# A change to a kernel

A Trainium2 kernel in Tile for eight cores. Each change is traced through the code before it is run; then its result is given, and at the end why.

## The inputs

From the reference program:

~~~python
kernel_name = 'mk_adj_preln_d2_adj_r2_ba2aaf'
~~~

The reference program's inputs, by name, type and shape, before any split over the cores:

~~~text
x: bfloat16 [32, 256, 128]
adj: bfloat16 [32, 256, 256]
L0_gnn_W: bfloat16 [128, 128]
L0_gnn_a: bfloat16 [256, 1]
L1_gnn_w_se: bfloat16 [3, 128]
L1_gnn_b_se: bfloat16 [3]
L1_gnn_conv1_w: bfloat16 [128, 128, 1]
L1_gnn_bn1_g: bfloat16 [128]
L1_gnn_bn1_b: bfloat16 [128]
L1_gnn_bn1_m: bfloat16 [128]
L1_gnn_bn1_v: bfloat16 [128]
L1_gnn_conv2_w: bfloat16 [128, 128, 17]
L1_gnn_bn2_g: bfloat16 [128]
L1_gnn_bn2_b: bfloat16 [128]
L1_gnn_bn2_m: bfloat16 [128]
L1_gnn_bn2_v: bfloat16 [128]
L1_gnn_w_msg: bfloat16 [128, 128]
L1_gnn_b_msg: bfloat16 [128]
L1_gnn_w_ih: bfloat16 [384, 256]
L1_gnn_b_ih: bfloat16 [384]
L1_gnn_w_hh: bfloat16 [384, 128]
L1_gnn_b_hh: bfloat16 [384]
~~~

## The kernel

This version passes the check below. Lines that stand in the diff are not repeated here, as marked.

~~~python
import concourse.tile as tile
from concourse import bass, mybir
from concourse.libnrt import (
    TRN2_NUM_CORES_PER_NODE,
    PhysicalAddress,
    get_dma_mask_from_physical,
    logical_to_physical_core_id,
)
BF = mybir.dt.bfloat16
F32 = mybir.dt.float32
ALU = mybir.AluOpType
ACTF = mybir.ActivationFunctionType
PE = mybir.EngineType.PE
POOL = mybir.EngineType.Pool
# ... lines 15 to 21 stand in the diff
def kernel(tc: tile.TileContext, ins: dict, outs: list) -> None:
    nc = tc.nc
# ... lines 24 to 42 stand in the diff
        wih_sb = cp.tile([128, 3, 256], BF, name="wih_sb")
        whh_sb = cp.tile([128, 3, 128], BF, name="whh_sb")
        c2_sb = cp.tile([128, 128, 17], BF, name="c2_sb")
# ... lines 46 to 333 stand in the diff
~~~

## The check

Each version is built for the chip and then run in the instruction-level simulator with its race detector on. The run must end, and the outputs must be finite and agree with the reference within bounds. A version can fail by a data race, a semaphore race, a deadlock, NaN or inf, wrong values, a read of memory that it has not written, or a refusal by the build. The simulator fills memory that was never written with NaN and refuses most reads of bytes that still belong to an earlier tile. Tile gives a tile its slot at its first write; tiles of one tag take their slots in the order in which the code first writes them, while other ready work may be reordered; a deadlock over slots is found when the kernel is built. The race detector takes semaphore waits and drains, with what follows from them, as order. Queue order serves between TensorE's matmuls and transposes, except in the row-tile case below; on another engine it does not order a compute instruction's write after an earlier compute instruction's read, whatever the distance. It also counts as data races, when nothing orders them, two engines on one PSUM bank and 32-partition quadrant, reads included; two matmuls from different row tiles of one tiling mode into one bank and quadrant; and two Pool instructions in which different Q7 cores both read or both write the same 16 partitions, the cores being counted from each operand's start partition. A wait on an engine's compute instruction covers its earlier compute instructions. Most reads of SBUF or PSUM bytes last written under another tensor's name are refused, padding included.

## Change 1, to the kernel above

~~~diff
--- before.py
+++ after.py
@@ -15,7 +15,8 @@
 SP = mybir.EngineType.SP
 EPS = 1e-5
 CORES = 8
-HALVES = 2
+NB = 4
+ROOT2 = 2.0 ** 0.5
 def input_shard_spec():
     ax = ("core_a", "core_b", "hbm")
     return {"x": (ax, None, None), "adj": (ax, None, None)}
@@ -24,19 +25,22 @@
     out = outs[0]
     x_v = ins["x"].rearrange("b (p t) f -> p b t f", t=2)
     adj_v = ins["adj"].rearrange("b (p t) j -> p b t j", t=2)
-    out_v = out.rearrange("(r h b) (p t) f -> h p r b (t f)", r=CORES, h=HALVES, t=2)
+    out_v = out.rearrange("(r b) (p t) f -> b p r (t f)", r=CORES, t=2)
     V, S, G, T, Y = nc.vector, nc.scalar, nc.gpsimd, nc.tensor, nc.sync
     with (
         tc.sbuf_pool(name="const", bufs=1) as cp,
         tc.sbuf_pool(name="work", bufs=1) as wp,
         tc.psum_pool(name="ps", bufs=8) as pp,
     ):
-        def ps(name, shape=None, dt=F32):
-            if dt == F32:
-                return pp.tile([128, 512], F32, name=name, tag="bank")
-            return pp.tile([128, 1024], BF, name=name, tag="bank")
-        x_sb = cp.tile([128, 4, 2, 128], BF, name="x_sb")
-        adj_sb = cp.tile([128, 4, 2, 256], BF, name="adj_sb")
+        def ps(name, dt=F32):
+            return pp.tile([128, 512 if dt == F32 else 1024], dt, name=name, tag="bank")
+        def per_batch(shape, dt, name):
+            return [wp.tile(shape, dt, name=f"{name}{b}") for b in range(NB)]
+        recv = per_batch([128, CORES, 2, 128], BF, "recv")
+        cc_ctx = tc.collective(replica_groups=[list(range(CORES))], shared_outs=[r[:] for r in recv], sems=NB)
+        cc = cc_ctx.__enter__()
+        x_sb = per_batch([128, 2, 128], BF, "x_sb")
+        adj_sb = per_batch([128, 2, 256], BF, "adj_sb")
         w_sb = cp.tile([128, 128], BF, name="w_sb")
         c1_sb = cp.tile([128, 128], BF, name="c1_sb")
         wm_sb = cp.tile([128, 128], BF, name="wm_sb")
@@ -46,288 +50,336 @@
         vecs = cp.tile([32, 128], BF, name="vecs")
         bmsg = cp.tile([128, 128], BF, name="bmsg")
         bse = cp.tile([128, 3], BF, name="bse")
-        for h in range(2):
-            Y.dma_start(out=x_sb[:, 2 * h:2 * h + 2], in_=x_v[:, 2 * h:2 * h + 2])
-        for h in range(2):
-            Y.dma_start(out=adj_sb[:, 2 * h:2 * h + 2], in_=adj_v[:, 2 * h:2 * h + 2])
-        Y.dma_start(out=c2_sb[:], in_=ins["L1_gnn_conv2_w"][:, :, :])
-        Y.dma_start(out=whh_sb[:], in_=ins["L1_gnn_w_hh"].rearrange("(g o) i -> o g i", g=3))
-        G.memset(vecs[:], 0.0)
-        mhalf = cp.tile([128, 4], F32, name="mhalf")
-        G.memset(mhalf[:], -0.5)
         ident = cp.tile([128, 128], BF, name="ident")
         half_id = cp.tile([128, 128], BF, name="half_id")
         ones = cp.tile([128, 128], BF, name="ones")
+        mhalf = cp.tile([128, 4], F32, name="mhalf")
+        rows = {}
+        for nm, k in (("b_ih", 3), ("b_hh", 3), ("bn1_g", 1), ("bn1_b", 1), ("bn1_m", 1), ("bn1_v", 1),
+                      ("bn2_g", 1), ("bn2_b", 1), ("bn2_m", 1), ("bn2_v", 1), ("w_se", 3)):
+            rows[nm] = (sum(k for _, k in rows.values()), k)
+        def load_vec(q, nm):
+            r, k = rows[nm]
+            src = ins["L1_gnn_" + nm]
+            q.dma_start(out=vecs[r:r + k, :], in_=src[:, :] if nm == "w_se" else src.rearrange("(g i) -> g i", g=k))
+        G.memset(vecs[:], 0.0)
         G.memset(ones[:], 1.0)
         G.affine_select(out=ident[:], in_=ones[:], compare_op=ALU.is_equal, fill=0.0,
                         base=0, pattern=[[-1, 128]], channel_multiplier=1)
-        V.tensor_scalar(half_id[:], ident[:], 0.5, None, op0=ALU.mult)
-        row = 0
-        rows = {}
-        for nm, k in (("b_ih", 3), ("b_hh", 3), ("bn1_g", 1), ("bn1_b", 1), ("bn1_m", 1), ("bn1_v", 1),
-                      ("bn2_g", 1), ("bn2_b", 1), ("bn2_m", 1), ("bn2_v", 1), ("w_se", 3)):
-            src = ins["L1_gnn_" + nm]
-            src = src[:, :] if nm == "w_se" else src.rearrange("(g i) -> g i", g=k)
-            S.dma_start(out=vecs[row:row + k, :], in_=src)
-            rows[nm] = row
-            row += k
-        G.dma_start(out=w_sb[:], in_=ins["L0_gnn_W"][:, :])
-        G.dma_start(out=c1_sb[:], in_=ins["L1_gnn_conv1_w"].rearrange("o i k -> o (i k)"))
+        G.memset(mhalf[:], -0.5)
+        Y.dma_start(out=x_sb[0][:], in_=x_v[:, 0])
+        Y.dma_start(out=adj_sb[0][:], in_=adj_v[:, 0])
+        for b in range(1, NB):
+            Y.dma_start(out=x_sb[b][:], in_=x_v[:, b])
+            Y.dma_start(out=adj_sb[b][:], in_=adj_v[:, b])
+        Y.dma_start(out=w_sb[:], in_=ins["L0_gnn_W"][:, :])
+        Y.dma_start(out=c1_sb[:], in_=ins["L1_gnn_conv1_w"].rearrange("o i k -> o (i k)"))
+        Y.dma_start(out=wih_sb[:], in_=ins["L1_gnn_w_ih"].rearrange("(g o) i -> o g i", g=3))
+        Y.dma_start(out=whh_sb[:], in_=ins["L1_gnn_w_hh"].rearrange("(g o) i -> o g i", g=3))
+        for nm in ("bn2_g", "bn2_v", "bn2_m", "bn2_b", "bn1_g", "bn1_b"):
+            load_vec(S, nm)
+        S.dma_start(out=c2_sb[:], in_=ins["L1_gnn_conv2_w"][:, :, :])
+        for nm in ("bn1_m", "bn1_v", "w_se", "b_ih", "b_hh"):
+            load_vec(G, nm)
         G.dma_start(out=wm_sb[:], in_=ins["L1_gnn_w_msg"][:, :])
-        G.dma_start(out=wih_sb[:], in_=ins["L1_gnn_w_ih"].rearrange("(g o) i -> o g i", g=3))
         G.dma_start(out=bmsg[:], in_=ins["L1_gnn_b_msg"].rearrange("(u f) -> u f", u=1).to_broadcast([128, 128]))
         G.dma_start(out=bse[:], in_=ins["L1_gnn_b_se"].rearrange("(u f) -> u f", u=1).to_broadcast([128, 3]))
-        pv = ps("pv", dt=BF)
-        T.transpose(pv[:, 0:32], vecs[:, :], ident[0:32, 0:32])
+        V.tensor_scalar(half_id[:], ident[:], 0.5, None, op0=ALU.mult)
+        adjT = per_batch([128, 2, 256], BF, "adjT")
+        mskT = per_batch([128, 2, 256], BF, "mskT")
+        zbc = per_batch([128, 256], BF, "zbc")
+        rdeg = per_batch([128, 2], F32, "rdeg")
+        zt = per_batch([128, 2], F32, "zt")
+        h0 = per_batch([128, 2, 128], BF, "h0_")
+        x1 = per_batch([128, 2, 128], BF, "x1_")
+        h1p = per_batch([128, 2, 128], BF, "h1p")
+        h1T = per_batch([128, 256], BF, "h1T")
+        c1o = per_batch([128, 2, 136], BF, "c1o")
+        xcv = per_batch([128, 256], BF, "xcv")
+        uv = per_batch([128, 2, 160], BF, "uv")
+        uvT = per_batch([128, 2, 256], BF, "uvT")
+        msg = per_batch([128, 2, 128], BF, "msg")
+        aT = per_batch([128, 2, 256], BF, "aT")
+        nmp = per_batch([128, 256], BF, "nmp")
+        ot = per_batch([128, 2, 128], BF, "ot")
+        def stats(src, b, tag):
+            st = wp.tile([128, 2, 6], F32, name=f"st{tag}{b}")
+            mv = wp.tile([128, 2, 2], F32, name=f"mv{tag}{b}")
+            rs = wp.tile([128, 2], F32, name=f"rs{tag}{b}")
+            for t in range(2):
+                V.bn_stats(st[:, t, :], src[:, t, :])
+            for t in range(2):
+                V.bn_aggr(mv[:, t, :], st[:, t, :])
+            V.tensor_scalar(rs[:], mv[:, :, 1], EPS, None, op0=ALU.add)
+            G.tensor_tensor(rs[:], rs[:], mhalf[:, 0:2], op=ALU.pow)
+            return mv, rs
+        def adjacency(b):
+            pa = ps("pa", BF)
+            for s in range(2):
+                for t in range(2):
+                    o = (s * 2 + t) * 128
+                    T.transpose(pa[:, o:o + 128], adj_sb[b][:, t, s::2], ident[:])
+            at = adjT[b][:].rearrange("p a b -> p (a b)")
+            if b == 0:
+                V.tensor_copy(at, pa[:, 0:512])
+            else:
+                S.copy(at, pa[:, 0:512])
+            V.tensor_scalar(mskT[b][:], adjT[b][:], 0.0, None, op0=ALU.is_gt)
+            pz = ps("pz")
+            for s in range(2):
+                T.matmul(pz[:, 0:256], lhsT=ones[:], rhs=mskT[b][:, s, :], start=(s == 0), stop=(s == 1))
+            S.activation(zbc[b][:], pz[:, 0:256], ACTF.Relu, scale=-1.0, bias=1.0)
+            pd = ps("pd")
+            for t in range(2):
+                for s in range(2):
+                    T.matmul(pd[:, t:t + 1], lhsT=mskT[b][:, s, t * 128:(t + 1) * 128], rhs=ones[:, 0:1],
+                             start=(s == 0), stop=(s == 1))
+            V.tensor_scalar(zt[b][:], pd[:, 0:2], 0.0, 256.0, op0=ALU.is_equal, op1=ALU.mult)
+            V.tensor_tensor(zt[b][:], zt[b][:], pd[:, 0:2], op=ALU.add)
+            V.reciprocal(rdeg[b][:], zt[b][:])
+        def norm1(b):
+            mv, rs = stats(x_sb[b], b, "a")
+            nb = wp.tile([128, 2], F32, name=f"nb{b}")
+            V.scalar_tensor_tensor(nb[:], mv[:, :, 0], -1.0, rs[:], op0=ALU.mult, op1=ALU.mult)
+            for t in range(2):
+                S.activation(h0[b][:, t, :], x_sb[b][:, t, :], ACTF.Relu, scale=rs[:, t:t + 1], bias=nb[:, t:t + 1])
+        def attention(b):
+            pc = ps("pcs")
+            for s in range(2):
+                T.matmul(pc[:, 0:1], lhsT=h0[b][:, s, :], rhs=ones[:, 0:1], start=(s == 0), stop=(s == 1))
+            csum = wp.tile([128, 1], F32, name=f"csum{b}")
+            V.tensor_copy(csum[:], pc[:, 0:1])
+            pg = ps("pg")
+            for s in range(2):
+                T.matmul(pg[:, 0:256], lhsT=h0[b][:, s, :], rhs=mskT[b][:, s, :], start=(s == 0), stop=(s == 1))
+            gT = wp.tile([128, 256], BF, name=f"gT{b}")
+            V.scalar_tensor_tensor(gT[:], zbc[b][:], csum[:, 0:1], pg[:, 0:256], op0=ALU.mult, op1=ALU.add)
+            pu = ps("pu")
+            for t in range(2):
+                T.matmul(pu[:, t * 128:(t + 1) * 128], lhsT=gT[:, t * 128:(t + 1) * 128], rhs=w_sb[:],
+                         start=True, stop=True)
+            ex = wp.tile([128, 2, 128], BF, name=f"ex{b}")
+            for t in range(2):
+                S.activation(ex[:, t, :], pu[:, t * 128:(t + 1) * 128], ACTF.Exp, scale=rdeg[b][:, t:t + 1])
+            V.tensor_scalar(ex[:], ex[:], 1.0, -1.0, op0=ALU.min, op1=ALU.add)
+            for t in range(2):
+                V.scalar_tensor_tensor(x1[b][:, t, :], pu[:, t * 128:(t + 1) * 128], rdeg[b][:, t:t + 1],
+                                       ex[:, t, :], op0=ALU.mult, op1=ALU.max)
+            V.tensor_tensor(x1[b][:], x1[b][:], x_sb[b][:], op=ALU.add)
+        def norm2(b):
+            mv, rs = stats(x1[b], b, "b")
+            for t in range(2):
+                V.tensor_scalar(h1p[b][:, t, :], x1[b][:, t, :], mv[:, t, 0:1], rs[:, t:t + 1],
+                                op0=ALU.subtract, op1=ALU.mult)
+            pt = ps("pt", BF)
+            for t in range(2):
+                T.transpose(pt[:, t * 128:(t + 1) * 128], h1p[b][:, t, :], ident[:])
+            V.tensor_scalar(h1T[b][:], pt[:, 0:256], 0.0, None, op0=ALU.max)
+        def conv(b):
+            p1 = ps("p1")
+            T.matmul(p1[:, 0:256], lhsT=c1T, rhs=h1T[b][:], start=True, stop=True)
+            S.activation(c1o[b][:, :, 4:132], p1[:, 0:256].rearrange("p (a c) -> p a c", a=2), ACTF.Relu,
+                         scale=bn_s[:, 0:1], bias=bn_b[:, 0:1])
+            p2 = ps("p2")
+            p2v = p2[:, 0:256].rearrange("p (t q) -> p t q", t=2)
+            T.matmul(p2[:, 0:256], lhsT=ident[:], rhs=h1T[b][:], start=True, stop=False)
+            for k in range(17):
+                if k % 2 == 0:
+                    sh = 4 + (k - 8) // 2
+                    T.matmul(p2v, lhsT=c2T[:, k, :], rhs=c1o[b][:, :, sh:sh + 128], start=False, stop=(k == 16))
+                else:
+                    for t in range(2):
+                        sh = 4 + (t + k - 8 - (1 - t)) // 2
+                        T.matmul(p2v[:, t, :], lhsT=c2T[:, k, :], rhs=c1o[b][:, 1 - t, sh:sh + 128],
+                                 start=False, stop=False)
+            S.activation(xcv[b][:], p2[:, 0:256], ACTF.Relu, bias=bn_b[:, 1:2])
+        def similarity(b):
+            pS = ps("pS")
+            for t in range(2):
+                T.matmul(pS[:, t * 3:t * 3 + 3], lhsT=h1T[b][:, t * 128:(t + 1) * 128], rhs=wse_t[:],
+                         start=True, stop=True)
+            sv = uv[b][:, :, 0:64].rearrange("p t (u k) -> p t u k", u=2)[:, :, :, 0:3]
+            V.scalar_tensor_tensor(sv, pS[:, 0:6].rearrange("p (t u k) -> p t u k", t=2, u=1).to_broadcast([128, 2, 2, 3]),
+                                   ROOT2, bse2[:].rearrange("p (t u k) -> p t u k", t=1, u=1).to_broadcast([128, 2, 2, 3]),
+                                   op0=ALU.mult, op1=ALU.add)
+            sq3 = wp.tile([128, 2, 3], F32, name=f"sq3{b}")
+            nq = wp.tile([128, 2, 1], F32, name=f"nq{b}")
+            G.tensor_tensor(sq3[:], uv[b][:, :, 0:3], uv[b][:, :, 0:3], op=ALU.mult)
+            G.tensor_tensor(nq[:], sq3[:, :, 0:1], sq3[:, :, 1:2], op=ALU.add)
+            G.tensor_tensor(nq[:], nq[:], sq3[:, :, 2:3], op=ALU.add)
+            G.tensor_scalar(nq[:], nq[:], -0.5, None, op0=ALU.mult)
+            hi, lo = uv[b][:, :, 3:38:34], uv[b][:, :, 4:39:34]
+            nqb = nq[:].to_broadcast([128, 2, 2])
+            G.tensor_copy(hi, nqb)
+            G.tensor_tensor(lo, nqb, hi, op=ALU.subtract)
+            pT = ps("pT", BF)
+            for o in range(2):
+                for t in range(2):
+                    T.transpose(pT[:, (o * 2 + t) * 128:(o * 2 + t + 1) * 128], uv[b][:, t, o * 32:o * 32 + 128], ident[:])
+            V.tensor_copy(uvT[b][:].rearrange("p a b -> p (a b)"), pT[:, 0:512])
+            pm = ps("pm")
+            T.matmul(pm[:, 0:256], lhsT=ident[:], rhs=bmsg[:].rearrange("p (a f) -> p a f", a=1).to_broadcast([128, 2, 128]),
+                     start=True, stop=False)
+            for t in range(2):
+                T.matmul(pm[:, t * 128:(t + 1) * 128], lhsT=h1T[b][:, t * 128:(t + 1) * 128], rhs=wmT,
+                         start=False, stop=(t == 1))
+            S.activation(msg[b][:].rearrange("p a b -> p (a b)"), pm[:, 0:256], ACTF.Relu)
+            pe_ = ps("pe")
+            for s in range(2):
+                T.matmul(pe_[:, s * 256:(s + 1) * 256], lhsT=uvT[b][:, 0, s * 128:(s + 1) * 128], rhs=uvT[b][:, 1, :],
+                         start=True, stop=True)
+            S.activation(aT[b][:].rearrange("p a b -> p (a b)"), pe_[:], ACTF.Exp)
+            G.tensor_tensor(aT[b][:], aT[b][:], adjT[b][:], op=ALU.mult)
+            pn = ps("pn")
+            for s in range(2):
+                T.matmul(pn[:, 0:256], lhsT=msg[b][:, s, :], rhs=aT[b][:, s, :], start=(s == 0), stop=(s == 1))
+            S.copy(nmp[b][:], pn[:, 0:256])
+        def gates(b):
+            hT, xc, nm = h1T[b][:], xcv[b][:], nmp[b][:]
+            def gate(parts, name):
+                p = ps(name)
+                for i, (w, r) in enumerate(parts):
+                    T.matmul(p[:, 0:256], lhsT=w, rhs=r, start=(i == 0), stop=(i == len(parts) - 1))
+                return p[:, 0:256]
+            def buf(name):
+                return wp.tile([128, 256], BF, name=f"{name}{b}")
+            pr = gate([(whT[:, 0, :], hT), (wihT(0, 1), nm), (wihT(0, 0), xc)], "pr")
+            rt = buf("rt")
+            S.activation(rt[:], pr, ACTF.Tanh, scale=0.5, bias=brz[:, 0:1])
+            V.tensor_scalar(rt[:], rt[:], 1.0, None, op0=ALU.add)
+            pgn = gate([(whT[:, 2, :], hT)], "pgn")
+            q = buf("q")
+            V.scalar_tensor_tensor(q[:], pgn, bhn[:, 0:1], rt[:], op0=ALU.add, op1=ALU.mult)
+            pin = gate([(wihT(2, 1), nm), (wihT(2, 0), xc), (ident[:], q[:])], "pin")
+            pz2 = gate([(whT[:, 1, :], hT), (wihT(1, 1), nm), (wihT(1, 0), xc)], "pz2")
+            zz = buf("zz")
+            S.activation(zz[:], pz2, ACTF.Tanh, scale=0.5, bias=brz[:, 1:2])
+            nn = buf("nn")
+            S.activation(nn[:], pin, ACTF.Tanh, bias=b_in)
+            dd = buf("dd")
+            V.tensor_tensor(dd[:], hT, nn[:], op=ALU.subtract)
+            V.scalar_tensor_tensor(dd[:], zz[:], 1.0, dd[:], op0=ALU.add, op1=ALU.mult)
+            po = ps("po")
+            for t in range(2):
+                sl = slice(t * 128, (t + 1) * 128)
+                T.matmul(po[:, sl], lhsT=nn[:, sl], rhs=ident[:], start=True, stop=False)
+                T.matmul(po[:, sl], lhsT=dd[:, sl], rhs=half_id[:], start=False, stop=True)
+            V.tensor_tensor(ot[b][:].rearrange("p a b -> p (a b)"), po[:, 0:256],
+                            x1[b][:].rearrange("p a b -> p (a b)"), op=ALU.add)
+        started = []
+        def send(batches):
+            for arm in tc.SwitchCoreId([POOL, SP], n=2 * TRN2_NUM_CORES_PER_NODE):
+                me = arm.logical % CORES
+                base = arm.logical - me
+                phys = [logical_to_physical_core_id(base + r, arm.node_id_4, trn_type="TRN2") for r in range(CORES)]
+                masks = [get_dma_mask_from_physical(phys[r], phys[0]) for r in range(CORES)]
+                to = PhysicalAddress.from_phys(phys[0], node_id=arm.node_id_4)
+                if me:
+                    for b in batches:
+                        cc.remote_dma(recv[b][:, me], ot[b][:], remote_sem=cc.sems[b], pid=to.pnc,
+                                      routing_id=to.rid, dma_engine_mask=masks[me])
+                    continue
+                if not started:
+                    cc.wait_entry_barrier(synchronizes=[r[:] for r in recv])
+                for b in batches:
+                    Y.dma_start(out=out_v[b, :, 0], in_=ot[b][:].rearrange("p t f -> p (t f)"))
+                for b in batches:
+                    cc.wait_inc(cc.sems[b], sum(m.bit_count() for m in masks[1:]), acquire=[recv[b][:]])
+                    Y.dma_start(out=out_v[b, :, 1:], in_=recv[b][:, 1:].rearrange("p r t f -> p r (t f)"))
+            started.append(1)
         cols = cp.tile([128, 32], F32, name="cols")
-        V.tensor_copy(cols[:], pv[:, 0:32])
         wse_t = cp.tile([128, 3], BF, name="wse_t")
-        r0 = rows["w_se"]
-        V.tensor_copy(wse_t[:], cols[:, r0:r0 + 3])
-        g0 = rows["bn1_g"]
-        def bn(k):
-            return cols[:, g0 + k:g0 + k + 5:4]
         bn_s = cp.tile([128, 2], F32, name="bn_s")
         bn_t = cp.tile([128, 2], F32, name="bn_t")
         bn_b = cp.tile([128, 2], F32, name="bn_b")
-        V.tensor_scalar(bn_s[:], bn(3), EPS, None, op0=ALU.add)
-        G.tensor_tensor(bn_s[:], bn_s[:], mhalf[:, 0:2], op=ALU.pow)
-        V.tensor_tensor(bn_s[:], bn_s[:], bn(0), op=ALU.mult)
-        V.tensor_tensor(bn_t[:], bn_s[:], bn(2), op=ALU.mult)
-        V.tensor_tensor(bn_b[:], bn(1), bn_t[:], op=ALU.subtract)
         brz = cp.tile([128, 2], F32, name="brz")
         bhn = cp.tile([128, 1], F32, name="bhn")
-        ri, rh = rows["b_ih"], rows["b_hh"]
-        V.tensor_tensor(brz[:], cols[:, ri:ri + 2], cols[:, rh:rh + 2], op=ALU.add)
-        V.tensor_scalar(brz[:], brz[:], 0.5, None, op0=ALU.mult)
-        V.tensor_scalar(bhn[:], cols[:, rh + 2:rh + 3], 0.5, None, op0=ALU.mult)
-        b_in = cols[:, ri + 2:ri + 3]
+        bse2 = cp.tile([128, 3], F32, name="bse2")
         wT = cp.tile([128, 8, 128], BF, name="wT")
         whT = cp.tile([128, 3, 128], BF, name="whT")
         c2s = cp.tile([128, 128, 17], BF, name="c2s")
         c2T = cp.tile([128, 17, 128], BF, name="c2T")
-        pw = ps("pw", dt=BF)
-        T.transpose(pw[:, 0:128], c1_sb[:], ident[:])
-        T.transpose(pw[:, 128:256], wm_sb[:], ident[:])
-        for g in range(3):
-            for c in range(2):
-                k = 2 + g * 2 + c
-                T.transpose(pw[:, k * 128:(k + 1) * 128], wih_sb[:, g, c * 128:(c + 1) * 128], ident[:])
-        S.copy(wT[:].rearrange("p a b -> p (a b)"), pw[:])
         c1T, wmT = wT[:, 0, :], wT[:, 1, :]
+        ri, rh = rows["b_ih"][0], rows["b_hh"][0]
+        b_in = cols[:, ri + 2:ri + 3]
         def wihT(g, c):
             return wT[:, 2 + g * 2 + c, :]
-        ph = ps("ph")
-        for g in range(3):
-            T.matmul(ph[:, g * 128:(g + 1) * 128], lhsT=whh_sb[:, g, :], rhs=(half_id if g == 2 else ident)[:],
-                     start=True, stop=True)
-        S.copy(whT[:].rearrange("p a b -> p (a b)"), ph[:, 0:384])
-        V.tensor_scalar(c2s[:], c2_sb[:], bn_s[:, 1:2], None, op0=ALU.mult)
-        for q in range(3):
-            n = 8 if q < 2 else 1
-            pc = ps("pc", dt=BF)
-            for k in range(n):
-                T.transpose(pc[:, k * 128:(k + 1) * 128], c2s[:, :, q * 8 + k], ident[:])
-            S.copy(c2T[:, q * 8:q * 8 + n, :].rearrange("p a b -> p (a b)"), pc[:, 0:n * 128])
-        adjT = [wp.tile([128, 2, 2, 256], BF, name=f"adjT{h}") for h in range(2)]
-        mskT = [wp.tile([128, 2, 2, 256], BF, name=f"mskT{h}") for h in range(2)]
-        zbc = [wp.tile([128, 2, 256], BF, name=f"zbc{h}") for h in range(2)]
-        rdeg = [wp.tile([128, 4], F32, name=f"rdeg{h}") for h in range(2)]
-        zt = [wp.tile([128, 4], F32, name=f"zt{h}") for h in range(2)]
-        h0 = [wp.tile([128, 4, 128], BF, name=f"h0_{h}") for h in range(2)]
-        x1 = [wp.tile([128, 4, 128], F32, name=f"x1_{h}") for h in range(2)]
-        h1p = [wp.tile([128, 4, 128], BF, name=f"h1p_{h}") for h in range(2)]
-        h1T = [wp.tile([128, 4, 128], BF, name=f"h1T_{h}") for h in range(2)]
-        c1o = [wp.tile([128, 2, 2, 136], BF, name=f"c1o_{h}") for h in range(2)]
-        xcv = [wp.tile([128, 4, 128], BF, name=f"xcv_{h}") for h in range(2)]
-        uv = [wp.tile([128, 2, 2, 2, 32], BF, name=f"uv_{h}") for h in range(2)]
-        for h in range(2):
-            G.memset(c1o[h][:], 0.0)
-            G.memset(uv[h][:], 0.0)
-            for b in range(2):
-                G.memset(uv[h][:, :, 0, b, 5:7], 1.0)
-                G.memset(uv[h][:, :, 1, b, 3:5], 1.0)
-        ot = [wp.tile([128, 4, 128], BF, name=f"ot_{h}") for h in range(2)]
-        recv = [wp.tile([128, CORES, 4, 128], BF, name=f"recv_{h}") for h in range(2)]
-        def layernorm(src, h, dst, tag):
-            st = wp.tile([128, 4, 6], F32, name=f"st{tag}{h}")
-            mv = wp.tile([128, 4, 2], F32, name=f"mv{tag}{h}")
-            rs = wp.tile([128, 4], F32, name=f"rs{tag}{h}")
-            for g in range(4):
-                V.bn_stats(st[:, g, :], src(g))
-            for g in range(4):
-                V.bn_aggr(mv[:, g, :], st[:, g, :])
-            V.tensor_scalar(rs[:], mv[:, :, 1], EPS, None, op0=ALU.add)
-            G.tensor_tensor(rs[:], rs[:], mhalf[:], op=ALU.pow)
-            for g in range(4):
-                V.tensor_scalar(dst[:, g, :], src(g), mv[:, g, 0:1], rs[:, g:g + 1],
-                                op0=ALU.subtract, op1=ALU.mult)
-        for h in range(2):
-            layernorm(lambda g: x_sb[:, 2 * h + g // 2, g % 2, :], h, h0[h], "a")
-            V.tensor_scalar(h0[h][:], h0[h][:], 0.0, None, op0=ALU.max)
-        for h in range(2):
-            pa = [ps("pa", dt=BF) for _ in range(1)][0]
-            for b in range(2):
-                for s in range(2):
-                    for t in range(2):
-                        o = ((b * 2 + s) * 2 + t) * 128
-                        T.transpose(pa[:, o:o + 128], adj_sb[:, 2 * h + b, t, s::2], ident[:])
-            S.copy(adjT[h][:].rearrange("p a b c -> p (a b c)"), pa[:])
-            V.tensor_scalar(mskT[h][:], adjT[h][:], 0.0, None, op0=ALU.is_gt)
-            pz = ps("pz")
-            for s in range(2):
-                T.matmul(pz[:], lhsT=ones[:], rhs=mskT[h][:, :, s, :], start=(s == 0), stop=(s == 1))
-            V.tensor_scalar(zbc[h][:].rearrange("p a b -> p (a b)"), pz[:], 0.0, None, op0=ALU.is_equal)
-            pd = ps("pd")
-            for g in range(4):
-                for s in range(2):
-                    T.matmul(pd[:, g:g + 1], lhsT=mskT[h][:, g // 2, s, (g % 2) * 128:(g % 2) * 128 + 128],
-                             rhs=ones[:, 0:1], start=(s == 0), stop=(s == 1))
-            V.tensor_scalar(zt[h][:], pd[:, 0:4], 0.0, 256.0, op0=ALU.is_equal, op1=ALU.mult)
-            V.tensor_tensor(zt[h][:], zt[h][:], pd[:, 0:4], op=ALU.add)
-            V.reciprocal(rdeg[h][:], zt[h][:])
-        groups = [list(range(CORES))]
-        with tc.collective(replica_groups=groups, shared_outs=[r[:] for r in recv], sems=2) as cc:
-            for h in range(2):
-                pc = ps("pcs")
-                for b in range(2):
-                    for s in range(2):
-                        T.matmul(pc[:, b:b + 1], lhsT=h0[h][:, b * 2 + s, :], rhs=ones[:, 0:1],
-                                 start=(s == 0), stop=(s == 1))
-                csum = wp.tile([128, 2], F32, name=f"csum{h}")
-                V.tensor_copy(csum[:], pc[:, 0:2])
-                pg = ps("pg")
-                for b in range(2):
-                    for s in range(2):
-                        T.matmul(pg[:, b * 256:(b + 1) * 256], lhsT=h0[h][:, b * 2 + s, :],
-                                 rhs=mskT[h][:, b, s, :], start=(s == 0), stop=(s == 1))
-                gT = wp.tile([128, 2, 256], BF, name=f"gT{h}")
-                for b in range(2):
-                    V.scalar_tensor_tensor(gT[:, b, :], zbc[h][:, b, :], csum[:, b:b + 1],
-                                           pg[:, b * 256:(b + 1) * 256], op0=ALU.mult, op1=ALU.add)
-                pu = ps("pu")
-                for g in range(4):
-                    T.matmul(pu[:, g * 128:(g + 1) * 128],
-                             lhsT=gT[:, g // 2, (g % 2) * 128:(g % 2) * 128 + 128], rhs=w_sb[:],
-                             start=True, stop=True)
-                ex = wp.tile([128, 4, 128], BF, name=f"ex{h}")
-                for g in range(4):
-                    S.activation(ex[:, g, :], pu[:, g * 128:(g + 1) * 128], ACTF.Exp, scale=rdeg[h][:, g:g + 1])
-                V.tensor_scalar(ex[:], ex[:], 1.0, -1.0, op0=ALU.min, op1=ALU.add)
-                for g in range(4):
-                    V.scalar_tensor_tensor(x1[h][:, g, :], pu[:, g * 128:(g + 1) * 128], rdeg[h][:, g:g + 1],
-                                           ex[:, g, :], op0=ALU.mult, op1=ALU.max)
-                V.tensor_tensor(x1[h][:], x1[h][:],
-                                x_sb[:, 2 * h:2 * h + 2].rearrange("p b t f -> p (b t) f"), op=ALU.add)
-                layernorm(lambda g: x1[h][:, g, :], h, h1p[h], "b")
-                pt = ps("pt", dt=BF)
-                for g in range(4):
-                    T.transpose(pt[:, g * 128:(g + 1) * 128], h1p[h][:, g, :], ident[:])
-                S.activation(h1T[h][:].rearrange("p a b -> p (a b)"), pt[:, 0:512], ACTF.Relu)
-                hT = h1T[h][:].rearrange("p a b -> p (a b)")
-                p1 = ps("p1")
-                T.matmul(p1[:], lhsT=c1T, rhs=hT, start=True, stop=True)
-                S.activation(c1o[h][:, :, :, 4:132], p1[:].rearrange("p (a b c) -> p a b c", a=2, b=2), ACTF.Relu,
-                             scale=bn_s[:, 0:1], bias=bn_b[:, 0:1])
-                p2 = ps("p2")
-                p2v = p2[:].rearrange("p (b t q) -> p b t q", b=2, t=2)
-                T.matmul(p2[:], lhsT=ident[:], rhs=hT, start=True, stop=False)
-                for k in range(17):
-                    if k % 2 == 0:
-                        sh = 4 + (k - 8) // 2
-                        T.matmul(p2[:], lhsT=c2T[:, k, :], rhs=c1o[h][:, :, :, sh:sh + 128], start=False, stop=(k == 16))
-                    else:
-                        for t in range(2):
-                            sh = 4 + (t + k - 8 - (1 - t)) // 2
-                            T.matmul(p2v[:, :, t, :], lhsT=c2T[:, k, :], rhs=c1o[h][:, :, 1 - t, sh:sh + 128],
-                                     start=False, stop=False)
-                S.activation(xcv[h][:].rearrange("p a b -> p (a b)"), p2[:], ACTF.Relu, bias=bn_b[:, 1:2])
-                pS = ps("pS")
-                for g in range(4):
-                    T.matmul(pS[:, g * 3:g * 3 + 3], lhsT=h1T[h][:, g, :], rhs=wse_t[:], start=True, stop=True)
-                pSv = pS[:, 0:12].rearrange("p (b t k) -> p t b k", b=2, t=2)
-                U, Vv = uv[h][:, :, 0], uv[h][:, :, 1]
-                sq3 = wp.tile([128, 2, 2, 3], F32, name=f"sq3{h}")
-                sq = wp.tile([128, 2, 2, 1], F32, name=f"sq{h}")
-                V.tensor_tensor(Vv[:, :, :, 0:3], pSv, bse[:].rearrange("p (a b k) -> p a b k", a=1, b=1).to_broadcast([128, 2, 2, 3]), op=ALU.add)
-                V.tensor_scalar(U[:, :, :, 0:3], Vv[:, :, :, 0:3], 2.0, None, op0=ALU.mult)
-                V.tensor_tensor(sq3[:], Vv[:, :, :, 0:3], Vv[:, :, :, 0:3], op=ALU.mult)
-                V.tensor_reduce(sq[:], sq3[:], axis=mybir.AxisListType.X, op=ALU.add)
-                V.tensor_scalar(Vv[:, :, :, 5:6], sq[:], -1.0, None, op0=ALU.mult)
-                V.scalar_tensor_tensor(Vv[:, :, :, 6:7], sq[:], -1.0, Vv[:, :, :, 5:6], op0=ALU.mult, op1=ALU.subtract)
-                V.tensor_copy(U[:, :, :, 3:5], Vv[:, :, :, 5:7])
-                pT = ps("pT", dt=BF)
-                for t in range(2):
-                    T.transpose(pT[:, t * 128:(t + 1) * 128], uv[h][:, t].rearrange("p a b k -> p (a b k)"), ident[:])
-                uT = wp.tile([64, 256], BF, name=f"uT{h}")
-                vT = wp.tile([64, 256], BF, name=f"vT{h}")
-                V.tensor_copy(uT[:], pT[0:64, 0:256])
-                V.tensor_copy(vT[:], pT[64:128, 0:256])
-                pm = ps("pm")
-                T.matmul(pm[:], lhsT=ident[:], rhs=bmsg[:].rearrange("p (a f) -> p a f", a=1).to_broadcast([128, 4, 128]),
-                         start=True, stop=False)
-                for g in range(4):
-                    T.matmul(pm[:, g * 128:(g + 1) * 128], lhsT=h1T[h][:, g, :], rhs=wmT, start=False, stop=(g == 3))
-                msg = wp.tile([128, 4, 128], BF, name=f"msg{h}")
-                V.tensor_scalar(msg[:].rearrange("p a b -> p (a b)"), pm[:], 0.0, None, op0=ALU.max)
-                aT = wp.tile([128, 2, 2, 256], BF, name=f"aT{h}")
-                for b in range(2):
-                    pe_ = ps("pe")
-                    for s in range(2):
-                        T.matmul(pe_[:, s * 256:(s + 1) * 256], lhsT=uT[32 * b:32 * b + 32, s * 128:(s + 1) * 128],
-                                 rhs=vT[32 * b:32 * b + 32, :], start=True, stop=True)
-                    S.activation(aT[:, b].rearrange("p a b -> p (a b)"), pe_[:], ACTF.Exp)
-                    V.tensor_tensor(aT[:, b], aT[:, b], adjT[h][:, b], op=ALU.mult)
-                pn = ps("pn")
-                for b in range(2):
-                    for s in range(2):
-                        T.matmul(pn[:, b * 256:(b + 1) * 256], lhsT=msg[:, b * 2 + s, :], rhs=aT[:, b, s, :],
-                                 start=(s == 0), stop=(s == 1))
-                nmp = wp.tile([128, 512], BF, name=f"nmp{h}")
-                V.tensor_copy(nmp[:], pn[:])
-                xc = xcv[h][:].rearrange("p a b -> p (a b)")
-                def gate(parts, name):
-                    p = ps(name)
-                    for i, (w, r) in enumerate(parts):
-                        T.matmul(p[:], lhsT=w, rhs=r, start=(i == 0), stop=(i == len(parts) - 1))
-                    return p
-                pr = gate([(whT[:, 0, :], hT), (wihT(0, 0), xc), (wihT(0, 1), nmp[:])], "pr")
-                rt = wp.tile([128, 512], BF, name=f"rt{h}")
-                S.activation(rt[:], pr[:], ACTF.Tanh, scale=0.5, bias=brz[:, 0:1])
-                V.tensor_scalar(rt[:], rt[:], 1.0, None, op0=ALU.add)
-                pgn = gate([(whT[:, 2, :], hT)], "pgn")
-                q = wp.tile([128, 512], BF, name=f"q{h}")
-                V.scalar_tensor_tensor(q[:], pgn[:], bhn[:, 0:1], rt[:], op0=ALU.add, op1=ALU.mult)
-                pin = gate([(wihT(2, 0), xc), (wihT(2, 1), nmp[:]), (ident[:], q[:])], "pin")
-                pz2 = gate([(whT[:, 1, :], hT), (wihT(1, 0), xc), (wihT(1, 1), nmp[:])], "pz2")
-                zt2 = wp.tile([128, 512], BF, name=f"zz{h}")
-                S.activation(zt2[:], pz2[:], ACTF.Tanh, scale=0.5, bias=brz[:, 1:2])
-                nn = wp.tile([128, 512], BF, name=f"nn{h}")
-                S.activation(nn[:], pin[:], ACTF.Tanh, bias=b_in)
-                dd = wp.tile([128, 512], BF, name=f"dd{h}")
-                V.tensor_tensor(dd[:], hT, nn[:], op=ALU.subtract)
-                V.scalar_tensor_tensor(dd[:], zt2[:], 1.0, dd[:], op0=ALU.add, op1=ALU.mult)
-                po = ps("po")
-                for g in range(4):
-                    sl = slice(g * 128, (g + 1) * 128)
-                    T.matmul(po[:, sl], lhsT=nn[:, sl], rhs=ident[:], start=True, stop=False)
-                    T.matmul(po[:, sl], lhsT=dd[:, sl], rhs=half_id[:], start=False, stop=True)
-                V.tensor_tensor(ot[h][:].rearrange("p a b -> p (a b)"), po[:],
-                                x1[h][:].rearrange("p a b -> p (a b)"), op=ALU.add)
-                for arm in tc.SwitchCoreId([POOL, SP], n=4 * TRN2_NUM_CORES_PER_NODE // 2):
-                    me = arm.logical % CORES
-                    base = arm.logical - me
-                    phys = [logical_to_physical_core_id(base + r, arm.node_id_4, trn_type="TRN2") for r in range(CORES)]
-                    masks = [get_dma_mask_from_physical(phys[r], phys[0]) for r in range(CORES)]
-                    if me:
-                        pa_ = PhysicalAddress.from_phys(phys[0], node_id=arm.node_id_4)
-                        cc.remote_dma(recv[h][:, me], ot[h][:], remote_sem=cc.sems[h], pid=pa_.pnc,
-                                      routing_id=pa_.rid, dma_engine_mask=masks[me])
-                    else:
-                        if h == 0:
-                            cc.wait_entry_barrier(synchronizes=[r[:] for r in recv])
-                        Y.dma_start(out=out_v[h, :, 0], in_=ot[h][:].rearrange("p (b t) f -> p b (t f)", b=2))
-                        cc.wait_inc(cc.sems[h], sum(m.bit_count() for m in masks[1:]), acquire=[recv[h][:]])
-                        rv = recv[h][:].rearrange("p r (b t) f -> p r b (t f)", b=2)
-                        for b in range(2):
-                            Y.dma_start(out=out_v[h, :, 1:, b], in_=rv[:, 1:, b])
+        def columns():
+            pv = ps("pv", BF)
+            T.transpose(pv[:, 0:32], vecs[:, :], ident[0:32, 0:32])
+            V.tensor_copy(cols[:], pv[:, 0:32])
+            g0 = rows["bn1_g"][0]
+            def bn(k):
+                return cols[:, g0 + k:g0 + k + 5:4]
+            V.tensor_scalar(bn_s[:], bn(3), EPS, None, op0=ALU.add)
+            G.tensor_tensor(bn_s[:], bn_s[:], mhalf[:, 0:2], op=ALU.pow)
+            V.tensor_tensor(bn_s[:], bn_s[:], bn(0), op=ALU.mult)
+            V.tensor_tensor(bn_t[:], bn_s[:], bn(2), op=ALU.mult)
+            V.tensor_tensor(bn_b[:], bn(1), bn_t[:], op=ALU.subtract)
+            V.tensor_scalar(c2s[:], c2_sb[:], bn_s[:, 1:2], None, op0=ALU.mult)
+            r0 = rows["w_se"][0]
+            V.tensor_copy(wse_t[:], cols[:, r0:r0 + 3])
+            V.tensor_tensor(brz[:], cols[:, ri:ri + 2], cols[:, rh:rh + 2], op=ALU.add)
+            V.tensor_scalar(brz[:], brz[:], 0.5, None, op0=ALU.mult)
+            V.tensor_scalar(bhn[:], cols[:, rh + 2:rh + 3], 0.5, None, op0=ALU.mult)
+            V.tensor_scalar(bse2[:], bse[:], ROOT2, None, op0=ALU.mult)
+        def weights_conv():
+            for q in range(3):
+                n = 8 if q < 2 else 1
+                pc = ps("pc", BF)
+                for k in range(n):
+                    T.transpose(pc[:, k * 128:(k + 1) * 128], c2s[:, :, q * 8 + k], ident[:])
+                S.copy(c2T[:, q * 8:q * 8 + n, :].rearrange("p a b -> p (a b)"), pc[:, 0:n * 128])
+        def weights_rest():
+            pw = ps("pw", BF)
+            T.transpose(pw[:, 0:128], c1_sb[:], ident[:])
+            T.transpose(pw[:, 128:256], wm_sb[:], ident[:])
+            for g in range(3):
+                for c in range(2):
+                    k = 2 + g * 2 + c
+                    T.transpose(pw[:, k * 128:(k + 1) * 128], wih_sb[:, g, c * 128:(c + 1) * 128], ident[:])
+            S.copy(wT[:].rearrange("p a b -> p (a b)"), pw[:])
+            ph = ps("ph")
+            for g in range(3):
+                T.matmul(ph[:, g * 128:(g + 1) * 128], lhsT=whh_sb[:, g, :], rhs=(half_id if g == 2 else ident)[:],
+                         start=True, stop=True)
+            S.copy(whT[:].rearrange("p a b -> p (a b)"), ph[:, 0:384])
+        for b in range(NB):
+            G.memset(c1o[b][:], 0.0)
+            G.memset(uv[b][:], 0.0)
+            G.memset(uv[b][:, :, 5:7], 1.0)
+            G.memset(uv[b][:, :, 35:37], 1.0)
+        norm1(0)
+        adjacency(0)
+        attention(0)
+        norm1(1)
+        adjacency(1)
+        norm2(0)
+        columns()
+        weights_rest()
+        weights_conv()
+        attention(1)
+        norm2(1)
+        for b in range(2, NB):
+            norm1(b)
+            adjacency(b)
+        conv(0)
+        similarity(0)
+        attention(2)
+        norm2(2)
+        conv(1)
+        similarity(1)
+        attention(3)
+        norm2(3)
+        gates(0)
+        conv(2)
+        similarity(2)
+        similarity(3)
+        gates(1)
+        send([0, 1])
+        conv(3)
+        gates(2)
+        send([2])
+        gates(3)
+        send([3])
+        cc_ctx.__exit__(None, None, None)
~~~

### Trace

1. Hunks in order.
 - Constants: `HALVES` goes; `NB = 4` and `ROOT2` come.
 - Setup: `out_v` becomes `b p r (t f)`. `ps` keeps tag "bank", 8 slots. `recv` is four tiles [128,8,2,128]. The collective is entered by hand with `sems=NB`. `x_sb` and `adj_sb` become per batch.
 - Body: loads are spread over three queues. Work becomes functions per batch. `x1` becomes bf16. `uv` is [128,2,160] with a 128-row contraction. More elementwise work goes to Pool. `send` is called for [0,1], [2], [3].

2. Names. Every late name (`cols`, `bn_s`, `bn_b`, `wse_t`, `brz`, `bhn`, `wT`, `c1T`, `wmT`, `wihT`, `b_in`, `bse2`, `whT` and `c2T` among them) is bound before the first call `norm1(0)`, and the closures read them only when called. `rows` is filled by `(sum(k for _, k in rows.values()), k)`: starts 0, 3, 6, 7, 8, 9, 10, 11, 12, 13, 14, so 17 of 32 rows. `bn(k)` takes columns 6+k and 10+k: gamma 6/10, beta 7/11, mean 8/12, variance 9/13. These match. Tile names carry `{b}`, and each function runs once per batch; "sta0" and "stb0" differ. No two tiles share a name.

3. Space. Per batch, `recv` is 4096 bytes and the rest about 15 KiB, so four batches take below 80 KiB; the constants add some 25 KiB. That is far from the roughly 208 KiB usable.

4. Unwritten reads. `vecs` is memset whole before the row loads, and `T.transpose(pv[:, 0:32], vecs[:, :], ...)` reads 32 rows: covered. `c1o` is memset, then columns 4:132 are rewritten. Taps: k=0 gives sh=0, k=16 gives sh=8, ending at 136, the width. For k=1, t=0 gives 0 and t=1 gives 1; for k=15, 7 and 8. All in bounds, with the same formula as the old layout. `uv` is zeroed over all 160 columns; the transposes read 0:128 and 32:160. `pa[:, 0:512]` is filled by four transposes of 128.

5. Is the new similarity the same function? `sv` views columns 0:64 as two groups of 32 and writes 0:3 and 32:35 with ROOT2·(pS + bse). `3:38:34` is columns 3 and 37; `4:39:34` is 4 and 38. Ones sit at 5, 6 and at 35, 36. So U is (√2s, hi, lo, 1, 1) and V is (√2s, 1, 1, hi, lo).
 In the transposes, o=0 puts U on partitions 0-6 and V on 32-38. o=1 starts at column 32, so V is on 0-6, and partitions 32-38 come from columns 64-70, which are zero. The stray V of o=0 therefore multiplies zero. The product is 2s·s' + n + n', with n = −0.5·Σ(√2s)² = −|s|². That is the old exponent. `lo` is the fp32 n minus the rounded `hi`, so the split keeps precision.

6. Operand legality there. `scalar_tensor_tensor` reads one PSUM tensor (`pS`) and one SBUF tensor (`bse2`), with three free dims, as the old `tensor_tensor` output had. Pool's operands `uv`, `sq3`, `nq`, `aT`, `adjT`, `rs` and `mhalf` are all SBUF, which respects the rule in the Trainium skill's PSUM page that GpSimd cannot touch PSUM. All Pool compute operands start at partition 0, so core k serves the same 16 partitions in each instruction. Do Pool's chained writes to `nq` race? They stay on the same cores, and Tile orders the dependencies.

7. Vector inputs. `gT` reads `zbc` and `pg`; `x1` reads `pu` and `ex`; `q` reads `pgn` and `rt`; `ot` reads `po` and `x1`. One PSUM tensor each. PSUM outputs of TensorE are fp32 for matmuls and bf16 for transposes.

8. Accumulation groups. `pd` column t closes before column t+1 starts. The second start clears bits, not data, and nothing more is added to column 0. `pu`, `pS`, `pe` and `po` likewise finish each group before the next start. `p2` starts once over 0:256 and every later tap has start=False; `pm` likewise. No open group is cleared.

9. ScalarE values. `zbc` is Relu(1 − count): count 0 gives 1, and counts of 1 and up give 0, equal to the old `is_equal`. Can `bias=1.0` be refused? The Trainium skill's ScalarE page allows scale and bias as immediates; how the builder realises the constant 1.0 is not visible, leaving a small risk. `norm1` gives Relu(rs·x − mean·rs), as `nb` is mean·(−1)·rs. This is right.

10. Precision. `x1` is now rounded to bf16 after the ELU and again after the add. Output `ot` was already bf16, so the extra error is a rounding or two of the output's own size. The bound is not shown; this is a modest risk.

11. PSUM slots. Eight banks, one tag, first writes in code order. In `gates`, `pin` holds its slot while its last matmul waits for `q`, which needs `pgn` and `rt` (from `pr`). All of these were allocated earlier, so no producer waits for a later slot. `pu`, read by ScalarE then VectorE, is ordered by Tile's bank tracking.

12. The output route. `out_v[b, :, 0]` is [128,256], matching `ot` flattened; `out_v[b, :, 1:]` and `recv[b][:, 1:]` are [128,7,256]. Row r·4+b agrees with the old `(r h b)`. A sender writes `recv[b][:, me]`, 128×2×128 on both sides.

13. Semaphores and hang. Each `cc.sems[b]` has seven senders, each with its own mask, and one wait for `sum(m.bit_count() for m in masks[1:])`; batches never share a semaphore. Core 0's explicit `cc.wait_entry_barrier` stands only in the first send: `started` is empty during all arms of the first send, and the append follows the loop. Could core 0's SP wait block work that peers need? SP's loads precede it, and peers need nothing from core 0 past the entry signal. Could a Pool arm hold up later Pool work? After `send([0, 1])` come `conv(3)`, `gates(2)` and `gates(3)`, none of which contains a `G.` line. No cycle appears. Entering the collective early only moves the ready point forward; no earlier line writes `recv`. `__exit__` runs inside the pools' `with`. The internals of `tc.collective` are not shown.

14. Weighing. No certain fault was found. The riskiest new access is the overlapping transpose window over `uv`, closed by `G.memset(uv[b][:], 0.0)` over all 160 columns. What remains is the immediate bias, the bf16 `x1`, and collective details not printed. The version should pass.

Verdict before the run: it passes the check (chance of passing: 83 in 100).

### Result

The version was refused by the build.

~~~text
AssertionError: scalar_tensor_tensor: in0 lowers to [[512, 128], [3, 2], [0, 2], [1, 3]], which has 3 free dimensions of more than one element; the compiler back end takes at most two besides the partition dimension (contiguous dimensions merge: slice or rearrange the operand so that they do, or issue one scalar_tensor_tensor per outer index) (the compiler back end: "ScalarTensorTensor instruction requires 2D or 3D inputs")
~~~

## Trying a fix

The message names `in0` of a `scalar_tensor_tensor`. In `similarity`, `pS[:, 0:6]` is viewed as t, u, k and broadcast over u. That gives partition pair [512, 128] and free pairs [3, 2], [0, 2], [1, 3]. The zero step between the other two stops any merging, so three free dimensions remain against a limit of two. The output `sv` has steps 160, 32 and 1 and cannot merge either. Change 1 brought this in by writing both copies with one `V.scalar_tensor_tensor`; step 6 counted the dimensions but judged them by the old `tensor_tensor`. The repair must give every operand two free dimensions: one instruction per group u, each over t and k. The other printed `scalar_tensor_tensor` calls use one free dimension at most.

~~~diff
--- before.py
+++ after.py
@@ -199,8 +199,8 @@
                 T.matmul(pS[:, t * 3:t * 3 + 3], lhsT=h1T[b][:, t * 128:(t + 1) * 128], rhs=wse_t[:],
                          start=True, stop=True)
-            sv = uv[b][:, :, 0:64].rearrange("p t (u k) -> p t u k", u=2)[:, :, :, 0:3]
-            V.scalar_tensor_tensor(sv, pS[:, 0:6].rearrange("p (t u k) -> p t u k", t=2, u=1).to_broadcast([128, 2, 2, 3]),
-                                   ROOT2, bse2[:].rearrange("p (t u k) -> p t u k", t=1, u=1).to_broadcast([128, 2, 2, 3]),
-                                   op0=ALU.mult, op1=ALU.add)
+            for u in range(2):
+                V.scalar_tensor_tensor(uv[b][:, :, u * 32:u * 32 + 3], pS[:, 0:6].rearrange("p (t k) -> p t k", t=2),
+                                       ROOT2, bse2[:].rearrange("p (t k) -> p t k", t=1).to_broadcast([128, 2, 3]),
+                                       op0=ALU.mult, op1=ALU.add)
             sq3 = wp.tile([128, 2, 3], F32, name=f"sq3{b}")
             nq = wp.tile([128, 2, 1], F32, name=f"nq{b}")
~~~

Each call now writes 2 by 3 elements per partition, at columns 0:3 or 32:35, with two free dimensions on the output and both inputs. Values and rounding match the refused form, and no tile or slot is added, only one Vector instruction per batch. Later parts of the build, `gates` and the three sends, likely had not been reached, and the bf16 `x1` is untested, so a hidden second fault is the main risk. Chance of passing: 80 in 100.

The patched version passed the check.

The run confirms that two calls with two free dimensions per operand are accepted and that nothing hidden fails, though the result was not run on a chip. The patch cures the fault for the check, adds no order, and gives up only the single instruction for both copies. "must give every operand two free dimensions" overstates: the message allows at most two for inputs, and no run tested the output `sv` alone.

## Why change 1 failed

The rule that decides the case comes from the message: a `scalar_tensor_tensor` input may have at most two free dimensions of more than one element after contiguous ones merge. Before the change, `V.tensor_tensor` added `bse` to `pSv` and a separate `V.tensor_scalar` on `Vv[:, :, :, 0:3]` made the second copy, so this limit never applied to the wide view.

On a chip. The build refuses this version, so no program exists and nothing reaches a chip.

The trace in hindsight. Step 6 went wrong. It reached the right line and passed it with "with three free dims, as the old `tensor_tensor` output had". That carried a pattern accepted for one instruction over to another, without asking what `scalar_tensor_tensor` takes. The first kernel gave a hint: its `V.tensor_tensor(Vv[:, :, :, 0:3], pSv, ...)` had three, but its `scalar_tensor_tensor` calls never exceeded two. The one on `Vv[:, :, :, 6:7]` ends in a dimension of one element, and the others used flat or single-index operands. That no printed call had the new shape was a reason for a lower chance, though not a proof of refusal.

Two slips had no part in the refusal. In step 2, "No two tiles share a name" holds only for the SBUF tiles: PSUM names such as `pa` repeat from batch to batch. In step 3, the constants come to about 20 KiB, not 25, and the space still suffices. The layout arithmetic of step 5, which the patched version keeps, and the row starts of step 2 recount correctly.

To carry over. When a broadcast view is fed to `scalar_tensor_tensor`, or a `tensor_tensor` is replaced by one, write out the [step, count] pairs of each operand and merge what is contiguous. An input with more than two free dimensions of more than one element is refused, even where `tensor_tensor` accepted the same shape.
